# A change to a kernel

A Trainium2 kernel in raw Bass. Each change is traced through the code before it is run; then its result is given, and at the end why.

## The inputs

From the reference program:

~~~python
kernel_name = 'mk_lm_tower_d1_tok_ids1024_r4_fa41df'
~~~

The reference program's inputs, by name, type and shape:

~~~text
x: int32 [16, 256]
L0_tok_emb: float32 [8000, 256]
L0_tok_w_q: float32 [256, 256]
L0_tok_w_k: float32 [256, 256]
L0_tok_w_v: float32 [256, 256]
L0_tok_pos_enc: float32 [512, 256]
L0_attn_ln_w: float32 [256]
L0_attn_ln_b: float32 [256]
L0_attn_in_proj_w: float32 [1288, 256]
L0_attn_conv_w: float32 [768, 4]
L0_attn_conv_b: float32 [768]
L0_attn_dt_bias: float32 [8]
L0_attn_A_log: float32 [8]
L0_attn_D: float32 [8]
L0_attn_norm_w: float32 [512]
L0_attn_out_proj_w: float32 [256, 512]
L0_ffn_w_router: float32 [256, 8]
L0_ffn_w1: float32 [8, 256, 1024]
L0_ffn_w2: float32 [8, 1024, 256]
L0_ffn_bias: float32 [1, 1, 256]
~~~

## The kernel

This version passes the check below. Parts that the changes do not touch are left out, as marked.

~~~python
import concourse.bass as bass
from concourse import mybir
from contextlib import ExitStack
F32 = mybir.dt.float32
F32R = mybir.dt.float32r
BF16 = mybir.dt.bfloat16
I32 = mybir.dt.int32
U32 = mybir.dt.uint32
ALU = mybir.AluOpType
ACT = mybir.ActivationFunctionType
AX = mybir.AxisListType
P = 128
EPS = 1e-5
LOG_TERMS = [2 * c for c in (0.1401222997817208, 0.13999570405708373, 0.20010849539480854, 0.333332065661304)]
class Turn:
    def __init__(self, reg, shift=0):
        self.reg, self.shift = reg, shift
    def value(self, factor, rest):
        return self.reg * factor + (self.shift * factor + rest)
class Signal:
    def __init__(self, sem, steps=1, credit=0):
        self.sem, self.steps, self.credit = sem, steps, credit
    def __getitem__(self, p):
        return self.sem
    def now(self, r, p, step=None):
        step = self.steps if step is None else step
        return r.value(2 * self.steps, self.credit - 2 * self.steps + p * self.steps + step)
# ... lines 28 to 35 left out
    def now(self, r, p):
        return r.value(self.per_turn, self.credit)
# ... lines 38 to 40 left out
class Chain:
    def __init__(self, eng, sem, links, r=None, p=0, times=2):
        self.eng, self.sem, self.links, self.count = eng, sem, links, 0
        self.r, self.p, self.times = r, p, times
    def mark(self, ins):
        self.count += 1
        ins.then_inc(self.sem, 1)
        return self.count
    def wait(self, count=None):
        self.eng.wait_ge(self.sem, self.value(self.count if count is None else count))
    def value(self, count):
        if self.r is None:
            return count
        return self.r.value(self.times * self.links, (self.p - self.times) * self.links + count)
    def close(self):
        assert self.count == self.links, self.count
# ... lines 57 to 69 left out
def lm_block(nc, tokens, emb, w_qT, w_kT, w_v, pos_encT, ln_w, ln_b, in_wT, conv_w, conv_b, dt_bias, A_log,
# ... lines 71 to 73 left out
    VOCAB, DM = emb.shape
    KD = DM // P
    L = 2 * P
    NB = T // L
    PAIRS = NB // 2
    DI = out_wT.shape[0]
    NH = dt_bias.shape[1]
    HD = DI // NH
    KI = DI // P
    NS = P
    CC = DI + 2 * NS
    MC = CC // P
    TAPS = conv_w.shape[2]
    NE = w_router.shape[2]
    FF = w1.shape[1]
    KF = FF // P
    CAP = 2 * T // NE
    NSLOT = NE * CAP
    JS = CAP // P
    GW = 4 * P
    NG = CAP // GW
    ROW = slots_dram.shape[1]
    C_W0, C_E0, C_TOK = DM, DM + 2, DM + 3
    assert (L, KD, MC, NS, TAPS) == (256, 2, 6, 128, 4) and NH * P == 1024 and NE == 8 and HD * NH == 4 * P
    FRONT_LINKS, BACK_LINKS, RESIDUAL_LINKS, ROUTING_LINKS, MOE_LINKS, N_EARLY, N_SMALL = 29, 4, 4, 14, 3, 2, 10
    with ExitStack() as ctx:
        def sb(name, shape, dt=F32, c=ctx):
            return c.enter_context(nc.sbuf_tensor(name, shape, dt))
        def sem(name):
            return ctx.enter_context(nc.semaphore(name))
# ... lines 104 to 107 left out
        ident = sb("ident", [P, P])
# ... lines 109 to 112 left out
        W_IN = KD * in_wT.shape[1]
        staged = w_raw[:, :, :].rearrange("p w n -> p (w n)")
        w_in = staged[:, 0:W_IN].rearrange("p (k n) -> p k n", k=KD)
# ... lines 116 to 118 left out
        tri = fb("tri", [P, P])
# ... lines 120 to 129 left out
        w_in_hi = fb("w_in_hi", [P, KD, in_wT.shape[1]], F32R)
        w_in_lo = fb("w_in_lo", [P, KD, in_wT.shape[1]], F32R)
        w_dt = fb("w_dt", [P, KD, NH])
        w_out = fb("w_out", [P, KI, DM])
# ... lines 134 to 138 left out
        nw = fb("nw", [P, KI])
        dtb = fb("dtb", [P, NH])
        alog = fb("alog", [P, NH])
        neg_a = fb("neg_a", [P, NH])
# ... lines 143 to 160 left out
        hT = [t[:, :, :] for t in hn]
# ... lines 162 to 164 left out
        xc = pair("xc", [P, MC, L])
# ... lines 166 to 168 left out
        seg_hi, seg = shared(("seg_hi", [P, KD, NH, P], F32R), ("seg", [P, KD, NH, P]))
        seg_lo, y, yT = shared(("seg_lo", [P, KD, NH, P], F32R), ("y", [P, KD, DI]), ("yT", [P, KD, KI, P]))
        gm = pair("gm", [P, KD, P])
        bs = pair("bs", [P, NS])
# ... lines 173 to 176 left out
        rows = pair("rows", [P, KD, ROW])
# ... lines 178 to 185 left out
        a_hi = pair("a_hi", [P, KD, NH], F32R); a_lo = pair("a_lo", [P, KD, NH], F32R)
        ea = pair("ea", [P, NH]); edec = pair("edec", [P, NH])
# ... lines 188 to 207 left out
        ye = [eb(f"ye{q}", [P, JS, DM]) for q in range(2)]
# ... lines 209 to 212 left out
        w_slot = [eb(f"w_slot{q}", [P, JS]) for q in range(2)]
        tok_slot = [eb(f"tok_slot{q}", [P, JS], I32) for q in range(2)]
        second.close()
        bank = [[ctx.enter_context(nc.psum_tensor(f"bank{p}{i}", [P, 512], F32)) for i in range(4)]
                for p in range(2)]
# ... lines 218 to 227 stand in the diff
        s_below = sem("s_below")
        s_masks = sem("s_masks")
        s_mask0 = sem("s_mask0")
        s_prep = sem("s_prep")
        s_nega = sem("s_nega")
# ... lines 233 to 246 left out
        conv_done = signal("conv_done", 3); xc_ready = signal("xc_ready", 3)
        dty_ready = signal("dty_ready"); dtn_ready = signal("dtn_ready"); dtw_ready = signal("dtw_ready"); a_ready = signal("a_ready")
        seg_in = signal("seg_in", 2)
        z_psum = signal("z_psum", 2); sz_ready = signal("sz_ready", 2)
        btg_psum = signal("btg_psum"); bs_ready = signal("bs_ready"); gm_ready = signal("gm_ready")
# ... lines 252 to 257 left out
        y_ready = signal("y_ready", 2); ss_ready = signal("ss_ready")
        yT_psum = signal("yT_psum", 2); yT_ready = signal("yT_ready", 2)
        msq_ready = signal("msq_ready"); rms_ready = signal("rms_ready")
        out_psum = signal("out_psum"); h2_ready = signal("h2_ready", 1, 2)
# ... lines 262 to 287 left out
        y_psum = sem("y_psum")
        ye_ready = sem("ye_ready")
# ... lines 290 to 293 left out
        H_BANKS, Y0, CHUNKS = 4, 2 * JS, KF
        CHUNK = 2 * KD * FF // CHUNKS
        def run_experts(loop, turn):
            with loop(1, NE // 2) as r:
                turn(r, False)
            turn(NE // 2, True)
        def bc(ap, shape):
            return ap.to_broadcast(shape)
        GROUPS = (2, 0, 1)
# ... lines 303 to 316 stand in the diff
            sp.dma_start(wqk_in[:, 0, :, :], w_qT.rearrange("(k p) n -> p k n", p=P)).then_inc(s_qk, 16)
            sp.dma_start(wqk_in[:, 1, :, :], w_kT.rearrange("(k p) n -> p k n", p=P)).then_inc(s_qk, 16)
# ... lines 319 to 325 stand in the diff
                (dtb[:, :], bc(dt_bias, [P, NH])), (cw[:, :, :], conv_w), (cb[:, :], conv_b),
                (dskip[:, :], bc(D_skip, [P, NH])), (wr[:, :, :], w_router), (bias_b[:, :], bc(bias, [P, DM])),
            ]
            assert len(small) == N_SMALL
# ... lines 330 to 341 stand in the diff
            sp.dma_start(w_raw[:, 1, :].rearrange("p (k f) -> p k f", k=KF),
                         w2[0:FF, :].rearrange("(k p) f -> p k f", p=P)).then_inc(w_loaded, 16)
            with sp.Fori(1, PAIRS + 1) as reg:
                r = Turn(reg)
                for p in range(2):
                    sp.wait_ge(hb_ready[p], hb_ready.now(r, p))
                    sp.dma_start(out[bass.ds(r.value(2 * L, p * L - 2 * L), L), :]
                                 .rearrange("(k p) n -> p k n", p=P), hb[p][:, :, :]).then_inc(hb_stored[p], 16)
            for p in range(2):
                sp.wait_ge(scattered[p], 64 * PAIRS)
                sp.wait_ge(hb_stored[p], 16 * (PAIRS + 1))
            sp.wait_ge(s_dump, 16)
            sp.wait_ge(part_done, 1)
            def load_weights(e):
                sp.wait_ge(w1_split, e)
                sp.wait_ge(w2_split, e)
                sp.dma_start(w_raw[:, 0, :].rearrange("p (k f) -> p k f", k=KD),
                             w1[bass.ds(e * DM, DM), :].rearrange("(k p) f -> p k f", p=P)).then_inc(w_loaded, 16)
# ... lines 360 to 384 left out
        def _(pool):
# ... lines 386 to 420 left out
            for p in range(2):
                pool.sem_inc(hb_stored[p], hb_stored.credit)
# ... lines 423 to 440 stand in the diff
                take_tokens(p, r.value(2 * KD, KD * p))
                hold(pool, idx_ready[p], idx_ready.now(r, p))
                gather(p)
            def norm_roots(r, p):
# ... lines 445 to 450 left out
                g.tensor_scalar(hu_s[p][:, :], lnr[p][:, 0, :], 1.0, 1.0, ALU.mult, ALU.add).then_inc(hu_coef[p], 1)
            def segment_inputs(r, p, c):
                pool.wait_ge(a_ready[p], a_ready.now(r, p))
                for part, a_part in ((seg_hi, a_hi), (seg_lo, a_lo)):
                    ins = g.tensor_tensor(part[p][:, c, :, :], bc(tri[:, :].unsqueeze(1), [P, NH, P]),
                                          bc(a_part[p][:, c, :].unsqueeze(2).bitcast(F32), [P, NH, P]), ALU.mult)
                ins.then_inc(seg_in[p], 1)
# ... lines 458 to 463 left out
            def skip_x(r, p, c):
                pool.wait_ge(xs_ready[p], xs_ready.now(r, p, c + 1))
                g.tensor_tensor(xs[p][:, c, :].rearrange("p (h d) -> p h d", h=NH),
                                xs[p][:, c, :].rearrange("p (h d) -> p h d", h=NH),
                                bc(dskip[:, :].unsqueeze(2), [P, NH, HD]), ALU.mult).then_inc(skip_ready[p], 1)
            def gated_root(r, p):
                pool.wait_ge(msq_ready[p], msq_ready.now(r, p))
                g.tensor_tensor(rms[p][:, :], msq[p][:, :], neg_half[:, 0:KD], ALU.pow).then_inc(rms_ready[p], 1)
# ... lines 472 to 476 left out
            def with_bias(r, p):
                pool.wait_ge(hb_stored[p], hb_stored.before(r, p))
                pool.wait_ge(h2_ready[p], h2_ready.now(r, p))
                g.tensor_tensor(hb[p][:, :, :], h2[p][:, :, :], bc(bias_b[:, :].unsqueeze(1), [P, KD, DM]),
                                ALU.add).then_inc(hb_ready[p], 1)
            def describe_rows(t, p):
# ... lines 483 to 486 left out
                g.tensor_tensor(rows[p][:, :, C_W0:C_W0 + 2], top[p][:, :, 0:2],
                                bc(linv[p][:, :].unsqueeze(2), [P, KD, 2]), ALU.mult).then_inc(row_info[p], 1)
# ... lines 489 to 502 left out
            def half(p, f, b, t, nf, final=False):
                q = 1 - p
                if not f:
# ... lines 506 to 519 stand in the diff
                    return
                if b:
                    decayed_x(b, q)
                norm_roots(f, p)
                if b:
                    skip_x(b, q, 0)
# ... lines 526 to 540 stand in the diff
                segment_inputs(f, p, 0)
                if t:
                    free_rows(t, p)
                    with_bias(t, p)
# ... lines 545 to 554 left out
            def add_rows(n, q, j):
                hold(pool, ye_ready, n * JS + (2 + j + 1 - JS))
                g.indirect_dma_start(out, bass.IndirectOffsetOnAxis(ap=tok_slot[q][:, j:j + 1], axis=0),
                                     ye[q][:, j, :], None, compute_op=ALU.add).then_inc(added, 16)
# ... lines 559 to 570 left out
            def write_sums():
                pool.wait_ge(summed_up, 1)
                for j in range(JS):
                    if j >= JS // 2:
                        hold(pool, ye_ready, 2 + JS * (NE - 1) + j + 1)
                    g.indirect_dma_start(out, bass.IndirectOffsetOnAxis(ap=tok_slot[1][:, j:j + 1], axis=0),
                                         ye[1][:, j, :], None).then_inc(added, 16)
                    pool.wait_ge(added, 16 * (JS * (NE - 1) + j + 1))
                pool.sem_inc(expert_added, 1)
            def experts(r, last):
                add_results(r * 2 - 1, 0)
                if last:
                    pool.wait_ge(slot_info, NE)
# ... lines 584 to 588 left out
        @block.scalar
        def _(act):
            sc = nc.scalar
# ... lines 592 to 599 stand in the diff
                return t.rearrange("p a b -> p (a b)")
            def query_side(r, p):
                act.wait_ge(tT_psum[p], tT_psum.now(r, p))
                copy(flat(tT[p][:, :, :]), bank[p][1][:, :], tT_ready[p])
# ... lines 604 to 609 left out
            def normed(r, p):
                act.wait_ge(hu_coef[p], hu_coef.now(r, p))
                for c in range(KD):
                    ins = sc.activation(hn[p][:, c, :], bank[p][0][:, c * DM:(c + 1) * DM], ACT.Identity,
                                        scale=lnr[p][:, 1, c:c + 1], bias=shift[p][:, 1, c:c + 1])
                ins.then_inc(hn_ready[p], 1)
            def norm_2(t, p):
                act.wait_ge(nm2_ready[p], nm2_ready.now(t, p))
                act.wait_ge(rows_free[p], rows_free.before(t, p))
                for c in range(KD):
                    ins = sc.activation(rows[p][:, c, 0:DM], h2[p][:, c, :], ACT.Identity,
                                        scale=lr2[p][:, c:c + 1], bias=nm2[p][:, c:c + 1])
                ins.then_inc(v2_ready[p], 1)
            def residuals(r, p):
                for c in range(KD):
                    ins = sc.activation(hu[p][:, c, :], bank[p][0][:, c * DM:(c + 1) * DM], ACT.Identity,
                                        scale=hu_s[p][:, c:c + 1], bias=shift[p][:, 0, c:c + 1])
                ins.then_inc(hu_ready[p], 1)
            def mixer_input(r, p):
                act.wait_ge(hnT_psum[p], hnT_psum.now(r, p))
                for dst in (hT_hi, hT):
                    for k in range(KD):
                        ins = sc.activation(dst[p][:, k, :], bank[p][1][:, k * L:(k + 1) * L], ACT.Identity,
                                            scale=lnw[:, k:k + 1], bias=lnb[:, k:k + 1])
# ... lines 634 to 639 left out
            def last_tap(r, p, i):
                j = GROUPS[i]
                act.wait_ge(xbc_psum[p], xbc_psum.now(r, p, i + 1))
                for h in range(2):
                    m = 2 * j + h
                    ins = sc.activation(xc[p][:, m, :], bank[p][XBC_BANK[i]][:, h * L:(h + 1) * L], ACT.Identity,
                                        scale=cw[:, m, TAPS - 1:TAPS], bias=cb[:, m:m + 1])
                ins.then_inc(tap_ready[p], 1)
            def silu_conv(r, p, i):
                j = GROUPS[i]
                act.wait_ge(conv_done[p], conv_done.now(r, p, i + 1))
                both = flat(xc[p][:, 2 * j:2 * j + 2, :])
                copy(both, both, xc_ready[p], ACT.Silu)
# ... lines 653 to 658 stand in the diff
                copy(ea[p][:, :], bank[p][3][:, 3 * P:3 * P + NH], bs_ready[p], ACT.Exp)
            def decay(r, p, i):
# ... lines 661 to 670 left out
            def state(r, p):
                act.wait_ge(state_psum[p], state_psum.now(r, p))
                copy(st[p][:, :], bank[p][3][:, :], st_ready[p])
            def squares(r, p):
                act.wait_ge(y_ready[p], y_ready.now(r, p))
                for c in range(KD):
                    ins = sc.activation(sz[p][:, c, :], y[p][:, c, :], ACT.Square, accum_out=ss[p][:, c:c + 1])
                ins.then_inc(ss_ready[p], 1)
            def transposed_y(r, p, c):
                act.wait_ge(yT_psum[p], yT_psum.now(r, p, c + 1))
                copy(flat(yT[p][:, c, :, :]), bank[p][YT_BANK[c]][:, :], yT_ready[p])
# ... lines 682 to 684 left out
            def router_exp(t, p):
                act.wait_ge(lg_ready[p], lg_ready.now(t, p))
                copy(flat(le[p][:, :, :]), flat(lg[p][:, :, :]), le_ready[p], ACT.Exp)
            def half(p, f, b, t, nf, final=False):
                q = 1 - p
                if b and not f:
# ... lines 691 to 713 stand in the diff
                if f:
                    query_side(f, p)
                if b:
                    silu_conv(b, q, 1)
                    silu_z(b, q, 0)
                    silu_z(b, q, 1)
# ... lines 720 to 725 stand in the diff
                    norm_2(t, p)
                if b:
# ... lines 728 to 762 left out
            def high_weights(n, q, m):
                if m == 0:
                    act.wait_ge(w_loaded, n * 32)
                    act.wait_ge(y_psum, n * JS)
# ... lines 767 to 769 left out
            def experts(r, last):
                for g in range(2 * NG):
                    for m in range(KF):
# ... lines 773 to 775 left out
                        sc.activation(hf[m % 2][:, :], h_bank[i % H_BANKS][:, :], ACT.Gelu_apprx_tanh)\
                            .then_inc(hf_ready, 1)
                        sc.activation(h_hi[:, m, :], h_bank[i % H_BANKS][:, :], ACT.Gelu_apprx_tanh)\
# ... lines 779 to 784 stand in the diff
        @block.vector
        def _(dve):
# ... lines 787 to 791 left out
            prep = Chain(dve, s_prep, 0)
            dve.wait_ge(s_tok, 16)
            prep.mark(vc.tensor_scalar(tok_neg[:, :], tok_all[:, 0:N_TILES], 0.0, float(VOCAB), ALU.is_lt, ALU.mult))
            prep.wait()
            prep.mark(vc.tensor_tensor(tok_neg[:, :], tok_neg[:, :], tok_all[:, 0:N_TILES], ALU.add))
            prep.wait()
# ... lines 798 to 803 left out
            def embedded(r, p):
                dve.wait_ge(xT_psum[p], xT_psum.now(r, p))
                vc.scalar_tensor_tensor(out=flat(xT[p][:, :, :]), in0=bank[p][3][:, :], scalar=float(DM) ** 0.5,
# ... lines 807 to 816 stand in the diff
                routing = Chain(dve, routing_chain, ROUTING_LINKS, t, p)
                def norm_stats(ch, p, src, st6, mean_var):
                    for c in range(KD):
                        last = ch.mark(vc.bn_stats(st6[:, c, :], src[:, c, :]))
                    hold(dve, ch.sem, ch.value(last))
                    for c in range(KD):
                        last = ch.mark(vc.bn_aggr(mean_var[:, c, :], st6[:, c, :]))
                    ch.wait()
# ... lines 825 to 828 left out
                def scale_v(r, p):
                    dve.wait_ge(probs_ready[p], probs_ready.now(r, p))
                    front.mark(vc.reciprocal(rinv[p][:, :], rsum[p][:, :]))
                    front.wait()
# ... lines 833 to 885 left out
                def conv(r, p, i):
# ... lines 887 to 889 left out
                    for back in range(1, TAPS):
                        for h in range(2):
                            m = 2 * j + h
                            if done[h]:
                                front.wait(done[h])
# ... lines 895 to 900 left out
                            elif h == 1:
                                ins.then_inc(conv_done[p], 1)
                            if i < 2:
# ... lines 904 to 912 stand in the diff
                    vc.tensor_tensor(heads(xdt[p][:, c, :]), heads(bank[p][XS_BANK[c]][:, :]),
                                     bc(dt_[p][:, c, :].unsqueeze(2), [P, NH, HD]), ALU.mult).then_inc(xdt_ready[p], 1)
                def decay_scores(r, p, c):
# ... lines 916 to 918 left out
                    vc.tensor_tensor(seg[p][:, c, :, :], seg[p][:, c, :, :], bc(gm[p][:, c, :].unsqueeze(1), [P, NH, P]),
                                     ALU.mult).then_inc(m_ready[c][p], 1)
                def gated(r, p, c, last):
                    dve.wait_ge(sz_ready[p], sz_ready.now(r, p, c + 1))
                    back.wait(last)
                    vc.tensor_tensor(y[p][:, c, :], y[p][:, c, :], sz[p][:, c, :], ALU.mult).then_inc(y_ready[p], 1)
                def first_y(r, p):
                    dve.wait_ge(yd_psum[p], yd_psum.now(r, p, 1))
                    dve.wait_ge(skip_ready[p], skip_ready.now(r, p, 1))
                    own = back.mark(vc.tensor_tensor(y[p][:, 0, :], bank[p][YD_BANK[0]][:, :], xs[p][:, 0, :], ALU.add))
# ... lines 929 to 933 left out
                def second_y(r, p):
                    back.wait(carried_y.last)
                    dve.wait_ge(skip_ready[p], skip_ready.now(r, p, 2))
                    back.mark(vc.tensor_tensor(y[p][:, 1, :], y[p][:, 1, :], xs[p][:, 1, :], ALU.add))
                    back.wait()
                    dve.wait_ge(yd_psum[p], yd_psum.now(r, p))
                    own = back.mark(vc.tensor_tensor(y[p][:, 1, :], bank[p][YD_BANK[1]][:, :], y[p][:, 1, :], ALU.add))
                    gated(r, p, 1, own)
                def mean_square(r, p):
# ... lines 943 to 950 stand in the diff
                    for c in range(KD):
                        ins = vc.scalar_tensor_tensor(out=h2[p][:, c, :], in0=bank[p][0][:, c * DM:(c + 1) * DM],
# ... lines 953 to 963 stand in the diff
                    routing.mark(vc.tensor_reduce(lmax[p][:, :], logits, AX.X, ALU.max, negate=True))
                    routing.wait()
                    vc.tensor_tensor(lg[p][:, :, :], logits, bc(lmax[p][:, :].unsqueeze(2), [P, KD, NE]), ALU.add)\
                        .then_inc(lg_ready[p], 1)
                def router_top(t, p):
                    dve.wait_ge(le_ready[p], le_ready.now(t, p))
                    summed = routing.mark(vc.tensor_reduce(lsum[p][:, :], le[p][:, :, :], AX.X, ALU.add))
                    for c in range(KD):
                        last = routing.mark(vc.max(top[p][:, c, :], le[p][:, c, :]))
                    routing.wait(summed)
                    routing.mark(vc.reciprocal(linv[p][:, :], lsum[p][:, :]))
                    hold(dve, routing.sem, routing.value(last))
                    for c in range(KD):
                        routing.mark(vc.max_index(topi[p][:, c, :], top[p][:, c, :], le[p][:, c, :]))
                    routing.wait()
                    routing.mark(vc.tensor_copy(topf[p][:, :, :], topi[p][:, :, 0:2]))
                    routing.wait()
# ... lines 981 to 986 left out
                def slots_of(t, p):
                    dve.wait_ge(pos_psum[p], pos_psum.now(t, p))
                    dve.wait_ge(slot_ready[p], slot_ready.before(t, p))
                    vc.tensor_tensor(ohp[p][:, :, :, :], oh[p][:, :, :, :],
                                     bc(bank[p][3][:, CHOICES:CHOICES + KD * NE].rearrange("p (c e) -> p c e", c=KD)
                                        .unsqueeze(2), [P, KD, 2, NE]), ALU.mult).then_inc(pos_taken[p], 1)
# ... lines 993 to 995 left out
                    routing.wait(summed)
# ... lines 997 to 999 left out
                    routing.wait(kept)
# ... lines 1001 to 1003 left out
                    routing.wait(placed)
                    vc.tensor_scalar(slot[p][:, :], sl[p][:, :], float(NSLOT), None, ALU.add).then_inc(slot_ready[p], 1)
                def count_choices(p):
                    for c in range(KD):
                        routing.mark(vc.tensor_tensor(oh_sum[:, :], oh_sum[:, :], ohs[p][:, c, :], ALU.add))
# ... lines 1009 to 1027 stand in the diff
                    routing.close()
                    return
# ... lines 1030 to 1036 stand in the diff
                    times_dt(b, q, 0)
# ... lines 1038 to 1043 stand in the diff
                    times_dt(b, q, 1)
                if t:
                    router_top(t, p)
# ... lines 1047 to 1094 left out
            def experts(r, last):
# ... lines 1096 to 1111 left out
                def split_x(g):
                    dve.wait_ge(xeT_psum, r * (2 * NG) + (g + 1 - 2 * NG))
                    for k in range(KD):
                        vc.tensor_copy(xe_hi[g % 2][:, k, :], x_bank[k][:, :]).then_inc(x_half, 1)
                    for k in range(KD):
                        dve.wait_ge(x_half, r * (2 * NG * KD) + (g * KD + k + 1 - 2 * NG * KD))
# ... lines 1118 to 1120 left out
                def split_h(g):
                    for m in range(KF):
                        i = KF * g + m
                        dve.wait_ge(hhi_ready, r * PER_TURN + (H_BANKS + i + 1 - PER_TURN))
                        vc.tensor_tensor(h_lo[:, m, :], hf[m % 2][:, :], h_hi[:, m, :].bitcast(F32), ALU.subtract)\
# ... lines 1126 to 1132 stand in the diff
                        if last and g == 2 * NG - 1 and n == 0:
                            dve.wait_ge(fetched[1], 16 * (JS // 2))
                        dve.wait_ge(y_psum, r * (2 * JS) + (Y0 + 4 * g + n + 1 - 2 * JS))
# ... lines 1136 to 1142 left out
                        ins.then_inc(ye_ready, 1)
# ... lines 1144 to 1165 left out
        def _(pe):
            te = nc.tensor
            def keep_clock(spare, times):
                for _ in range(times):
                    te.matmul(bank[spare][1][:, 0:P], ident[:, :], ident[:, :], start=True, stop=True)
# ... lines 1171 to 1182 left out
            def to_xT(r, p):
                pe.wait_ge(gathered[p], gathered.before(r, p))
                transposes(p, 3, [xg[p][:, c, k * P:(k + 1) * P] for k in range(KD) for c in range(KD)])\
                    .then_inc(xT_psum[p], 1)
            def half(p, f, b, t, nf, final=False):
# ... lines 1188 to 1200 left out
                def scores(r, p):
# ... lines 1202 to 1207 left out
                def attend(r, p):
# ... lines 1209 to 1219 left out
                def project(p, dst, transposed, k, tokens_, columns, first_, last_):
                    h_hi_, h_lo_ = (t[:, k, tokens_] for t in (hT_hi[p], hT_lo[p]))
                    w_hi_, w_lo_ = (t[:, k, columns] for t in (w_in_hi, w_in_lo))
                    pairs_ = ((h_hi_, w_hi_), (h_hi_, w_lo_), (h_lo_, w_hi_))
                    for n, (h_, w_) in enumerate(pairs_):
                        ins = te.matmul(dst, *((w_, h_) if transposed else (h_, w_)), start=first_ and n == 0,
# ... lines 1226 to 1232 stand in the diff
                            ins = te.matmul(bank[p][1][:, c * NH:(c + 1) * NH], hT[p][:, k, c * P:(c + 1) * P],
                                            w_dt[:, k, :], start=(k == 0), stop=(k == KD - 1))
# ... lines 1235 to 1250 left out
                def project_z(r, p, c):
                    pe.wait_ge(conv_done[p], conv_done.now(r, p, c + 1))
                    for k in range(KD):
# ... lines 1254 to 1273 stand in the diff
                        pe.wait_ge(sz_ready[p], sz_ready.now(r, p, 2))
                    if i == 3:
# ... lines 1276 to 1305 left out
                def from_state(r, p):
                    pe.wait_ge(st_ready[p], st_ready.now(r, p))
                    pe.wait_ge(decay_ready[p], decay_ready.now(r, p))
                    te.matmul(bank[p][2][:, :], xc[p][:, KI + 1, P:2 * P], st[p][:, :], start=True, stop=True)\
                        .then_inc(yo_psum[p], 1)
                def to_yT(r, p, c):
# ... lines 1312 to 1325 stand in the diff
                        pe.wait_ge(v_ready[p], v_ready.now(f, p))
                    transposes(p, 2, [rows[p][:, c, k * P:(k + 1) * P] for k in range(KD) for c in range(KD)])\
                        .then_inc(v2T_psum[p], 1)
                def route(t, p):
                    pe.wait_ge(v2T_ready[p], v2T_ready.now(t, p))
                    for c in range(KD):
                        for k in range(KD):
                            ins = te.matmul(bank[p][3][:, c * NE:(c + 1) * NE], v2T[p][:, k, c * P:(c + 1) * P],
                                            wr[:, k, :], start=(k == 0), stop=(k == KD - 1))
                    ins.then_inc(logit_psum[p], 1)
                def choices_before(t, p):
                    pe.wait_ge(ohs_ready[p], ohs_ready.now(t, p))
                    for c in range(KD):
# ... lines 1339 to 1342 left out
                        ins = te.matmul(dst, ones_b[:, :], oh_sum[:, :], start=False, stop=True)
                    ins.then_inc(pos_psum[p], 1)
                q = 1 - p
# ... lines 1346 to 1376 stand in the diff
                    keep_clock(p, LAST["v2T"])
                    to_v2T(t, p)
                    keep_clock(p, LAST["route"])
# ... lines 1380 to 1390 left out
                if not b:
                    keep_clock(q, FILL["scores"])
# ... lines 1393 to 1399 stand in the diff
                if b:
                    segment_sums(b, q, 0)
# ... lines 1402 to 1433 left out
                if nf:
                    if b:
                        pe.wait_ge(yT_ready[q], yT_ready.now(b, q, 1))
# ... lines 1437 to 1440 left out
                    to_yT(b, q, 1)
                if f:
# ... lines 1443 to 1450 stand in the diff
            run_batches(te.Fori, half, PAIRS)
            keep_clock(0, 38)
            pe.wait_ge(part_done, 1)
            pe.sem_inc(y_psum, Y0)
# ... lines 1455 to 1458 left out
            def experts(r, last):
                def turn_x(g):
                    q, half_ = g // NG % 2, g % NG
                    loaded = xe_loaded[half_]
                    pe.wait_ge(loaded[q], loaded.now(Turn(r, g // (2 * NG)), q))
                    pe.wait_ge(xe_split, r * (2 * NG) + (1 + g - 2 * NG))
# ... lines 1465 to 1553 left out
~~~

## The check

Each version is built for the chip and then run in the instruction-level simulator with its race detector on. The run must end, and the outputs must be finite and agree with the reference within bounds. A version can fail by a data race, a semaphore race, a deadlock, NaN or inf, wrong values, a read of memory that it has not written, or a refusal by the build. The simulator fills memory that was never written with NaN and refuses most reads of bytes that still belong to an earlier tile.

## Change 1, to the kernel above

~~~diff
--- before.py
+++ after.py
@@ -218,10 +218,11 @@
         s_qk = sem("s_qk")
         s_early = sem("s_early")
         s_small = sem("s_small")
-        s_win = sem("s_win")
+        s_win = [sem(f"s_win{k}") for k in range(KD)]
         s_wout = sem("s_wout")
         w_out_ready = sem("w_out_ready")
         w_in_split = sem("w_in_split")
+        w_in_low0 = sem("w_in_low0")
         s_tok = sem("s_tok")
         hold.counts = {nc.vector.engine: sem("dve_held"), nc.gpsimd.engine: sem("pool_held")}
         s_clamped = sem("s_clamped")
@@ -303,14 +304,14 @@
         XBC_BANK, Z_BANK, SEG_BANK = (2, 0, 3), (2, 0), (1, 3, 0, 2)
         CHOICES = KD * NE
         XS_BANK, YD_BANK, YT_BANK = (2, 1), (1, 0), (3, 1)
-        FILL = dict(t=3, scores=2, attend=5, hT=18, dt=8)
-        DRAIN = dict(state=2, seg0=3, seg1=2, seg2=2, own=2, yT0=2, yT1=2, out=2)
+        FILL = dict(t=4, scores=4, attend=7, hT=30, dt=12)
+        DRAIN = dict(rows=2, seg0=2, rows1=8, state=6, yT1=5, out=4)
         LAST = dict(v2T=19, route=2, choices=8)
         PER_TURN = 2 * NG * KF
         h_bank = bank[0]
         x_bank = bank[1][0:2]
         y_bank = bank[1][2:4]
-        block = ctx.enter_context(nc.Block())
+        block = ctx.enter_context(nc.Block(no_gpsimd_drain=True))
         @block.sync
         def _(sp):
             sp.dma_start(tok_all[:, 0:N_TILES], tokens).then_inc(s_tok, 16)
@@ -319,7 +320,8 @@
             sp.dma_start(posT[:, :, :], pos_encT).then_inc(s_early, 16)
             sp.dma_start(wv[:, :, :], w_v.rearrange("(k p) n -> p k n", p=P)).then_inc(s_early, 16)
             sp.wait_ge(gathered[0], gathered.per_turn)
-            sp.dma_start(w_in[:, :, :], in_wT.rearrange("(k p) n -> p k n", p=P)).then_inc(s_win, 16)
+            for k in range(KD):
+                sp.dma_start(w_in[:, k, :], in_wT[k * P:(k + 1) * P, :]).then_inc(s_win[k], 16)
             sp.dma_start(w_out[:, :, :], out_wT.rearrange("(k p) n -> p k n", p=P)).then_inc(s_wout, 16)
             small = [
                 (lnw[:, :], ln_w), (lnb[:, :], ln_b), (alog[:, :], bc(A_log, [P, NH])), (nw[:, :], norm_w),
@@ -330,12 +332,15 @@
             for dst, src in small:
                 sp.dma_start(dst, src).then_inc(s_small, 16)
             sp.wait_ge(s_template, 1)
-            sp.wait_ge(s_win, 16)
+            for loaded in s_win:
+                sp.wait_ge(loaded, 16)
             sp.wait_ge(s_wout, 16)
             sp.dma_start(slots_dram.rearrange("(n p) c -> p n c", p=P),
                          zero_row[:, :].unsqueeze(1).to_broadcast([P, NSLOT // P, ROW])).then_inc(s_fill, 16)
             sp.dma_start(out[T:T + P, :], zero_row[:, 0:DM]).then_inc(s_dump, 16)
-            sp.wait_ge(w_in_split, 4)
+            sp.wait_ge(w_in_split, KD + 1)
+            sp.wait_ge(w_in_low0, 1)
+            sp.wait_ge(w_out_ready, 1)
             sp.wait_ge(s_wqk, 1)
             sp.dma_start(w_raw[:, 0, :].rearrange("p (k f) -> p k f", k=KD),
                          w1[0:DM, :].rearrange("(k p) f -> p k f", p=P)).then_inc(w_loaded, 16)
@@ -423,18 +428,18 @@
             pool.sem_inc(rows_free.sem, rows_free.credit)
             pool.sem_inc(tok_next.sem, tok_next.credit)
             pool.wait_ge(s_masks, 1)
-            pool.wait_ge(s_win, 16)
+            for k in range(KD):
+                pool.wait_ge(s_win[k], 16)
+                g.tensor_copy(w_in_hi[:, k, :], w_in[:, k, :]).then_inc(w_in_split, 1)
             g.tensor_copy(w_dt[:, :, :], w_in[:, :, DI + CC:])
-            for k in range(KD):
-                g.tensor_copy(w_in_hi[:, k, :], w_in[:, k, :]).then_inc(w_in_split, 1)
-            for k in range(KD):
-                pool.wait_ge(w_in_split, 1 + k)
-                g.tensor_tensor(w_in_lo[:, k, :], w_in[:, k, :], w_in_hi[:, k, :].bitcast(F32), ALU.subtract)\
-                    .then_inc(w_in_split, 1)
-            pool.wait_ge(s_wout, 16)
-            pool.wait_ge(s_small, 16 * N_SMALL)
-            g.tensor_tensor(w_out[:, :, :], w_out[:, :, :], bc(nw[:, :].unsqueeze(2), [P, KI, DM]), ALU.mult)\
-                .then_inc(w_out_ready, 1)
+            pool.wait_ge(w_in_split, KD)
+            g.tensor_tensor(w_in_lo[:, 1, :], w_in[:, 1, :], w_in_hi[:, 1, :].bitcast(F32), ALU.subtract)\
+                .then_inc(w_in_split, 1)
+            def scale_w_out():
+                pool.wait_ge(s_wout, 16)
+                pool.wait_ge(s_small, 16 * N_SMALL)
+                g.tensor_tensor(w_out[:, :, :], w_out[:, :, :], bc(nw[:, :].unsqueeze(2), [P, KI, DM]), ALU.mult)\
+                    .then_inc(w_out_ready, 1)
             def gather_next(r, p):
                 hold(pool, xT_psum[p], xT_psum.now(r, p))
                 hold(pool, gathered[p], gathered.before(r, p))
@@ -506,14 +511,16 @@
                     if b:
                         decayed_x(b, q)
                         skip_x(b, q, 0)
+                        skip_x(b, q, 1)
+                        pool.wait_ge(y_ready[q], y_ready.now(b, q))
+                        with_bias(Turn(b.reg, b.shift - 1), q)
                         second_root(t, p)
-                        skip_x(b, q, 1)
+                        gated_root(b, q)
                         with_bias(t, p)
                         describe_rows(t, p)
-                        gated_root(b, q)
                         second_root(b, q)
+                        with_bias(b, q)
                     else:
-                        with_bias(t, p)
                         describe_rows(t, p)
                     scatter_rows(t, p)
                     free_rows(t, p)
@@ -526,15 +533,15 @@
                     skip_x(b, q, 1)
                 if not final:
                     gather_next(f, p)
+                if not b:
+                    scale_w_out()
                 if t:
                     describe_rows(t, p)
                     scatter_rows(t, p)
                 if not nf:
                     segment_inputs(f, p, 0)
                     gated_root(b, q)
-                    segment_inputs(f, p, 1)
                     free_rows(t, p)
-                    with_bias(t, p)
                     return
                 if b:
                     gated_root(b, q)
@@ -592,8 +599,6 @@
             act.wait_ge(s_wqk, 1)
             sc.activation(wqk[:, :, :].rearrange("p k n -> p (k n)"), bank[0][0][:, :], ACT.Copy,
                           scale=float(DM) ** -0.5).then_inc(s_wqk, 1)
-            act.wait_ge(s_small, 16 * N_SMALL)
-            sc.activation(neg_a[:, :], alog[:, :], ACT.Exp).then_inc(s_nega, 1)
             def copy(dst, src, signal_, func=ACT.Copy, **kw):
                 sc.activation(dst, src, func, **kw).then_inc(signal_, 1)
             def flat(t):
@@ -653,6 +658,13 @@
             def silu_z(r, p, c):
                 act.wait_ge(z_psum[p], z_psum.now(r, p, c + 1))
                 copy(sz[p][:, c, :], bank[p][Z_BANK[c]][:, :], sz_ready[p], ACT.Silu)
+            def state_copy(r, p):
+                act.wait_ge(btg_psum[p], btg_psum.now(r, p))
+                sc.activation(bs[p][:, :], bank[1 - p][3][:, 0:NS], ACT.Copy)
+                copy(ea[p][:, :], bank[1 - p][3][:, 3 * P:3 * P + NH], bs_ready[p])
+            def carry_exp(r, p):
+                act.wait_ge(bs_ready[p], bs_ready.now(r, p))
+                sc.activation(ea[p][:, :], ea[p][:, :], ACT.Exp)
             def state_inputs(r, p):
                 act.wait_ge(btg_psum[p], btg_psum.now(r, p))
                 sc.activation(bs[p][:, :], bank[p][3][:, 0:NS], ACT.Copy)
@@ -691,23 +703,24 @@
                     silu_conv(b, q, 0)
                     silu_conv(b, q, 1)
                     silu_z(b, q, 0)
+                    silu_z(b, q, 1)
                     silu_conv(b, q, 2)
-                    silu_z(b, q, 1)
-                    state_inputs(b, q)
+                    state_copy(b, q)
                     x_rows(b, q, 0)
                     decay(b, q, 0)
                     decay(b, q, 1)
                     end_decay(b, q)
                     x_rows(b, q, 1)
+                    carry_exp(b, q)
                     decay(b, q, 2)
                     decay(b, q, 3)
                     state(b, q)
+                    transposed_y(b, q, 0)
+                    transposed_y(b, q, 1)
+                    squares(b, q)
                     norm_2(t, p)
                     transposed_rows(t, p)
-                    transposed_y(b, q, 0)
                     router_exp(t, p)
-                    transposed_y(b, q, 1)
-                    squares(b, q)
                     return
                 if b:
                     silu_conv(b, q, 0)
@@ -720,6 +733,9 @@
                     silu_conv(b, q, 2)
                 if f:
                     score_exps(f, p)
+                if f and not b:
+                    act.wait_ge(s_small, 16 * N_SMALL)
+                    sc.activation(neg_a[:, :], alog[:, :], ACT.Exp).then_inc(s_nega, 1)
                 if b:
                     state_inputs(b, q)
                 if t:
@@ -779,6 +795,12 @@
                             .then_inc(hhi_ready, 1)
                         if g % NG == NG - 1 and not (last and g // NG):
                             high_weights(r * 2 + g // NG, 1 - g // NG, m)
+                    if last and g == 2 * NG - 2:
+                        for j in (2, 3):
+                            act.wait_ge(ye_ready, 2 + JS * (NE - 1) + j)
+                            act.wait_ge(y_psum, Y0 + JS * (NE - 1) + j + 1)
+                            sc.activation(ye[1][:, j, :], y_bank[j % 2][:, 0:DM], ACT.Copy,
+                                          scale=w_slot[1][:, j:j + 1]).then_inc(ye_ready, 1)
             for m in range(CHUNKS):
                 high_weights(1, 0, m)
             run_experts(sc.Fori, experts)
@@ -807,10 +829,9 @@
                                         in1=flat(posT[:, :, :]), op0=ALU.mult, op1=ALU.add).then_inc(xT_ready[p], 1)
             dve.wait_ge(s_early, 16 * N_EARLY)
             embedded(Turn(1), 0)
-            dve.wait_ge(s_small, 16 * N_SMALL)
-            dve.wait_ge(s_nega, 1)
-            prep.mark(vc.tensor_scalar(neg_a[:, :], neg_a[:, :], -1.0, None, ALU.mult))
-            prep.wait()
+            dve.wait_ge(w_in_split, 1)
+            vc.tensor_tensor(w_in_lo[:, 0, :], w_in[:, 0, :], w_in_hi[:, 0, :].bitcast(F32), ALU.subtract)\
+                .then_inc(w_in_low0, 1)
             def half(p, f, b, t, nf, final=False):
                 front = Chain(dve, front_chain, FRONT_LINKS, f, p)
                 back = Chain(dve, back_chain, BACK_LINKS, b, 1 - p)
@@ -904,9 +925,15 @@
                                 softplus(r, p, 2 * (TAPS - 1) * i + 2 * (back - 1) + h)
                     if i == 1:
                         softplus(r, p, 4 * (TAPS - 1))
-                def mask_scores(r, p):
+                def segment_inputs(r, p, part, a_part):
+                    dve.wait_ge(a_ready[p], a_ready.now(r, p))
+                    ins = vc.tensor_tensor(part[p][:, 1, :, :], bc(tri[:, :].unsqueeze(1), [P, NH, P]),
+                                           bc(a_part[p][:, 1, :].unsqueeze(2).bitcast(F32), [P, NH, P]), ALU.mult)
+                    if part is seg_lo:
+                        ins.then_inc(seg_in[p], 1)
+                def mask_scores(r, p, where):
                     dve.wait_ge(bs_ready[p], bs_ready.now(r, p))
-                    vc.tensor_tensor(gm[p][:, :, :], bank[p][3][:, P:3 * P].rearrange("p (c l) -> p c l", c=KD),
+                    vc.tensor_tensor(gm[p][:, :, :], bank[where][3][:, P:3 * P].rearrange("p (c l) -> p c l", c=KD),
                                      bc(tri[:, :].unsqueeze(1), [P, KD, P]), ALU.mult).then_inc(gm_ready[p], 1)
                 def times_dt(r, p, c):
                     dve.wait_ge(xs_ready[p], xs_ready.now(r, p, c + 1))
@@ -943,8 +970,7 @@
                     dve.wait_ge(ss_ready[p], ss_ready.now(r, p))
                     vc.tensor_scalar(msq[p][:, :], ss[p][:, :], 1.0 / DI, EPS, ALU.mult, ALU.add)\
                         .then_inc(msq_ready[p], 1)
-                def residual(r, p):
-                    own = Chain(dve, residual_chain, RESIDUAL_LINKS, r, p)
+                def residual_sum(r, p):
                     dve.wait_ge(out_psum[p], out_psum.now(r, p))
                     dve.wait_ge(rms_ready[p], rms_ready.now(r, p))
                     dve.wait_ge(hu_ready[p], hu_ready.now(r, p))
@@ -953,11 +979,16 @@
                                                       scalar=rms[p][:, c:c + 1], in1=hu[p][:, c, :],
                                                       op0=ALU.mult, op1=ALU.add)
                     ins.then_inc(h2_ready[p], 1)
+                def residual_norm(r, p):
+                    own = Chain(dve, residual_chain, RESIDUAL_LINKS, r, p)
                     hold(dve, h2_ready[p], h2_ready.now(r, p))
                     norm_stats(own, p, h2[p], stats2[p], mv2[p])
                     vc.tensor_scalar(lm2[p][:, :], mv2[p][:, :, 0], -1.0, None, ALU.mult)
                     vc.tensor_scalar(lv2[p][:, :], mv2[p][:, :, 1], EPS, None, ALU.add).then_inc(lv2_ready[p], 1)
                     own.close()
+                def residual(r, p):
+                    residual_sum(r, p)
+                    residual_norm(r, p)
                 def router_in(t, p):
                     dve.wait_ge(logit_psum[p], logit_psum.now(t, p))
                     logits = bank[p][3][:, 0:KD * NE].rearrange("p (c e) -> p c e", c=KD)
@@ -1009,19 +1040,22 @@
                         routing.wait()
                 q = 1 - p
                 if b and not f:
-                    mask_scores(b, q)
+                    mask_scores(b, q, p)
+                    segment_inputs(b, q, seg_hi, a_hi)
                     times_dt(b, q, 0)
+                    segment_inputs(b, q, seg_lo, a_lo)
                     decay_scores(b, q, 0)
-                    residual(t, p)
                     times_dt(b, q, 1)
                     decay_scores(b, q, 1)
+                    residual_sum(t, p)
                     first_y(b, q)
                     carried_y(b, q)
                     second_y(b, q)
+                    residual_norm(t, p)
+                    mean_square(b, q)
+                    residual(b, q)
                     router_in(t, p)
                     router_top(t, p)
-                    mean_square(b, q)
-                    residual(b, q)
                     slots_of(t, p)
                     count_choices(p)
                     back.close()
@@ -1030,7 +1064,7 @@
                 if f:
                     query_max(f, p)
                 if b:
-                    mask_scores(b, q)
+                    mask_scores(b, q, q)
                 if f:
                     scale_v(f, p)
                 if b:
@@ -1038,6 +1072,11 @@
                     decay_scores(b, q, 0)
                 if f:
                     norm_1(f, p)
+                if f and not b:
+                    dve.wait_ge(s_small, 16 * N_SMALL)
+                    dve.wait_ge(s_nega, 1)
+                    prep.mark(vc.tensor_scalar(neg_a[:, :], neg_a[:, :], -1.0, None, ALU.mult))
+                    prep.wait()
                 if t:
                     router_in(t, p)
                 if b:
@@ -1126,7 +1165,7 @@
                             .then_inc(hlo_ready, 1)
                 def weigh(g):
                     q, half = g // NG, g % NG
-                    for n in range(4):
+                    for n in range(2 if last and g == 2 * NG - 2 else 4):
                         if half == NG - 1 and n >= 2 and not (last and q):
                             low_weights(r * 2 + q, 1 - q, n - 2, (w1_split, w2_split)[n - 2])
                         j = 4 * half + n
@@ -1226,7 +1265,8 @@
                                         stop=last_ and n == 2)
                     return ins
                 def project_dt(r, p):
-                    pe.wait_ge(w_in_split, 4)
+                    pe.wait_ge(w_in_split, KD + 1)
+                    pe.wait_ge(w_in_low0, 1)
                     pe.wait_ge(hT_ready[p], hT_ready.now(r, p))
                     for c in range(KD):
                         for k in range(KD):
@@ -1254,20 +1294,22 @@
                         ins = project(p, bank[p][Z_BANK[c]][:, :], False, k, slice(c * P, (c + 1) * P), slice(0, DI),
                                       k == 0, k == KD - 1)
                     ins.then_inc(z_psum[p], 1)
-                def state_inputs(r, p):
+                def state_inputs(r, p, where):
                     pe.wait_ge(xc_ready[p], xc_ready.now(r, p, 1))
-                    pe.wait_ge(conv_done[p], conv_done.now(r, p, 3))
+                    if where == p:
+                        pe.wait_ge(conv_done[p], conv_done.now(r, p, 3))
                     pe.wait_ge(a_ready[p], a_ready.now(r, p))
-                    te.transpose(bank[p][3][:, 0:P], xc[p][:, KI, 0:P], ident[:, :])
+                    te.transpose(bank[where][3][:, 0:P], xc[p][:, KI, 0:P], ident[:, :])
                     for c in range(KD):
-                        te.matmul(bank[p][3][:, (c + 1) * P:(c + 2) * P], xc[p][:, KI, c * P:(c + 1) * P],
+                        te.matmul(bank[where][3][:, (c + 1) * P:(c + 2) * P], xc[p][:, KI, c * P:(c + 1) * P],
                                   xc[p][:, KI + 1, c * P:(c + 1) * P], start=True, stop=True)
-                    te.matmul(bank[p][3][:, 3 * P:3 * P + NH], tri[:, :], a_[p][:, 1, :], start=True, stop=True)\
+                    te.matmul(bank[where][3][:, 3 * P:3 * P + NH], tri[:, :], a_[p][:, 1, :], start=True, stop=True)\
                         .then_inc(btg_psum[p], 1)
                 def segment_sums(r, p, i):
                     c, half = i // 2, i % 2
                     pe.wait_ge(seg_in[p], seg_in.now(r, p, c + 1))
                     if i == 1:
+                        pe.wait_ge(conv_done[p], conv_done.now(r, p, 3))
                         pe.wait_ge(bs_ready[p], bs_ready.now(r, p))
                         pe.wait_ge(gm_ready[p], gm_ready.now(r, p))
                     if i == 2:
@@ -1312,14 +1354,18 @@
                     pe.wait_ge(y_ready[p], y_ready.now(r, p, c + 1))
                     transposes(p, YT_BANK[c], [y[p][:, c, k * P:(k + 1) * P] for k in range(KI)])\
                         .then_inc(yT_psum[p], 1)
+                def project_rows(r, p, c):
+                    pe.wait_ge(w_out_ready, 1)
+                    pe.wait_ge(yT_ready[p], yT_ready.now(r, p, c + 1))
+                    for k in range(KI):
+                        ins = te.matmul(bank[p][0][:, c * DM:(c + 1) * DM], yT[p][:, c, k, :], w_out[:, k, :],
+                                        start=(k == 0), stop=(k == KI - 1))
+                    if c == KD - 1:
+                        ins.then_inc(out_psum[p], 1)
                 def project_out(r, p):
-                    pe.wait_ge(w_out_ready, 1)
                     pe.wait_ge(yT_ready[p], yT_ready.now(r, p))
                     for c in range(KD):
-                        for k in range(KI):
-                            ins = te.matmul(bank[p][0][:, c * DM:(c + 1) * DM], yT[p][:, c, k, :], w_out[:, k, :],
-                                            start=(k == 0), stop=(k == KI - 1))
-                    ins.then_inc(out_psum[p], 1)
+                        project_rows(r, p, c)
                 def to_v2T(t, p):
                     pe.wait_ge(v2_ready[p], v2_ready.now(t, p))
                     if f:
@@ -1346,31 +1392,29 @@
                 if b and not f:
                     project_z(b, q, 0)
                     project_z(b, q, 1)
-                    keep_clock(p, DRAIN["state"])
-                    state_inputs(b, q)
+                    state_inputs(b, q, p)
+                    keep_clock(p, DRAIN["rows"])
                     x_to_rows(b, q, 0)
                     keep_clock(p, DRAIN["seg0"])
                     segment_sums(b, q, 0)
-                    keep_clock(p, DRAIN["seg1"])
                     segment_sums(b, q, 1)
+                    keep_clock(p, DRAIN["rows1"])
                     x_to_rows(b, q, 1)
-                    keep_clock(p, DRAIN["seg2"])
                     segment_sums(b, q, 2)
                     segment_sums(b, q, 3)
+                    keep_clock(p, DRAIN["state"])
                     chunk_state(b, q)
-                    keep_clock(p, DRAIN["own"])
                     own_chunk(b, q, 0)
-                    to_v2T(t, p)
                     from_state(b, q)
-                    keep_clock(p, DRAIN["own"])
                     own_chunk(b, q, 1)
-                    keep_clock(p, DRAIN["yT0"])
                     to_yT(b, q, 0)
-                    route(t, p)
-                    keep_clock(p, DRAIN["yT1"])
+                    pe.wait_ge(y_ready[q], y_ready.now(b, q))
+                    project_rows(b, q, 0)
                     to_yT(b, q, 1)
                     keep_clock(p, DRAIN["out"])
-                    project_out(b, q)
+                    project_rows(b, q, 1)
+                    to_v2T(t, p)
+                    route(t, p)
                     choices_before(t, p)
                     return
                 if not f:
@@ -1393,7 +1437,7 @@
                 if f:
                     scores(f, p)
                 if b:
-                    state_inputs(b, q)
+                    state_inputs(b, q, q)
                     x_to_rows(b, q, 0)
                 if f:
                     values(f, p)
@@ -1443,8 +1487,8 @@
                     project_channels(f, p, 2)
                 if b:
                     project_out(b, q)
+            to_xT(Turn(1), 0)
             keep_clock(1, 2)
-            to_xT(Turn(1), 0)
             pe.wait_ge(s_wqk, 2)
             pe.wait_ge(s_early, 16 * N_EARLY)
             pe.wait_ge(s_below, 1)
~~~

### Trace

1. The hunks, in diff order:
- `s_win` becomes one semaphore per k, and `w_in_low0` is new.
- The fill counts change, and the block gets `no_gpsimd_drain=True`.
- SP loads `w_in` in KD pieces and waits on `w_in_split` KD+1, `w_in_low0` and `w_out_ready`.
- Pool prologue: the high parts come first, then `w_dt`, then the low part of k=1. `scale_w_out` moves into the first half.
- Pool drain: the order changes, and one `with_bias` moves from the last fed half into the drain. `segment_inputs(f, p, 1)` is removed from Pool's last fed half.
- ACT: `neg_a` moves, `state_copy` and `carry_exp` are new, the drain is reordered, and two `ye` slices are weighed on ACT.
- DVE: the low part of k=0, `segment_inputs` on DVE for c=1, `mask_scores(where)`, the residual split in two, a new drain order, and `neg_a` moved.
- PE: `state_inputs(where)`, a `conv_done` wait moved, `project_rows`, a new drain order, and `to_xT` first.

2. Prologue. Can a wait on `w_in_split` be met by the wrong engine? Only Pool increments it: KD = 2 for the high parts, then 1 for the low part, so 3 in all. DVE waits for 1, which means high k=0 is written, and `s_win[0]` stands behind it. DVE's own result goes on the separate `w_in_low0`. `project_dt` waits for 3 and for `w_in_low0` 1. The copy to `w_dt` lies on Pool before the third increment. SP reloads `w_raw` only after both, so the staged reads are covered.

3. `scale_w_out` waits on `s_wout` and on `s_small` 160. SP issues those DMAs before it waits on `w_out_ready`, so no cycle appears. `project_rows` keeps the wait on `w_out_ready`.

4. `neg_a`: ACT waits on `s_small` and increments `s_nega`. DVE waits on both after `norm_1` in the `f and not b` half. The a values come from `softplus` inside `conv`, later in the front chain. The exact place of the first ACT use of `lnw` is left out.

5. The drain indices. The last fed half has p=1, b at 0 and t at 1 (turn PAIRS-1). The drain half has p=0, q=1, b = (PAIRS, 1) and t = (PAIRS, 0). The moved call `with_bias(Turn(b.reg, b.shift - 1), q)` names (PAIRS-1, 1), the batch that was dropped. It reads `h2[1]`, which `residual(b, q)` later overwrites. That write waits on `rms_ready[q]`, which Pool's `gated_root(b, q)` raises after the moved `with_bias`. The overwrite is ordered.

6. `state_inputs(b, q, p)` writes `bank[0][3]`. Its earlier user is `yT` c=0 of batch (PAIRS, 0), and PE already waited on `yT_ready` in `project_out` of the half before. Later `route(t, p)` writes the same bank. `segment_sums` i=1 has waited on `bs_ready` and `gm_ready`, so both readers are finished. The dropped `conv_done` 3 guards `bank[q][3]`, and `SEG_BANK[1]` = 3 is its next writer, behind the moved wait.

7. `carry_exp` rewrites `ea` with no signal of its own. ACT issues `state` after it, `st_ready` follows, and `from_state` waits on that before `yo_psum`. The Trainium skill's PSUM page describes ScalarE's queue as strict FIFO, so this path covers a reader behind `yo_psum`. The body of `carried_y` is left out.

8. `project_rows(b, q, 0)` writes `bank[q][0]`, which holds `yd` of c=1. PE waits for the full `y_ready` first, and `second_y` has read the bank by then. ACT runs `transposed_y` 0, then 1, then `squares`. PE's `to_yT(1)` needs only `yT_ready` 1 in front of it, so the order moves on. DVE's `residual(b, q)` needs `gated_root`, which Pool runs before `describe_rows`. No cycle.

9. The `ye` slices on ACT. Do ACT and DVE increments of `ye_ready` mix? ACT waits for the two DVE slices, then adds j=2 and j=3. DVE's next slice needs `y_psum` of g = 2·NG-1. That needs `h_hi` of that g, which ACT makes after its two `ye` instructions. The increments are ordered by the visible dataflow. Where PE places hidden and output matmuls is left out.

10. `seg_in`, declared with 2 steps. For batch (PAIRS, 1), let B be the value before it. Pool runs `segment_inputs(f, p, 0)` in the last fed half, and its `ins.then_inc(seg_in[p], 1)` raises one step. The second step now comes from DVE in the drain: `if part is seg_lo: ins.then_inc(seg_in[p], 1)`. PE's `segment_sums(b, q, 0)` waits with `seg_in.now(r, p, c + 1)`, that is B+1. Either increment can give B+1. Does anything put Pool's first?

11. DVE's waits before that increment are these. `mask_scores` waits on `bs_ready`, which leads to ACT's `state_copy`, to `btg_psum`, to PE's `xc_ready` and `a_ready`. `segment_inputs` waits on `a_ready`. `times_dt(b, q, 0)` waits on `xs_ready`, behind PE's `x_to_rows(0)`, which is before PE's `seg_in` wait. None visibly comes from Pool after its c=0 products.

12. Could an earlier Pool signal carry the order? In the last fed half Pool issues `norm_roots`, `skip_x`, gather, describe and scatter before `segment_inputs(f, p, 0)`, so their signals prove nothing about it. What follows it is `gated_root(b, q)`, raising `rms_ready[0]`, and `free_rows`. DVE waits on that `rms_ready` in `residual_sum(t, p)`, which the new order places after both `segment_inputs` and both `decay_scores`. ACT meets `rows_free` only in `norm_2`, after `state_copy`. No printed line orders the two increments.

13. Effect: if Pool is late, DVE's c=1 step satisfies B+1 and PE reads `seg_hi`/`seg_lo` of c=0 too early. In ordinary timing Pool is probably earlier, since it needs little beyond `a_ready` and its own queue, so values would come out right. The wait nevertheless can be met by different increments.

14. Weighing. Placement, banks and drain order hold on the printed lines. The one open place is `seg_in[1]` in the drain, raised by two engines with a wait between the two steps. The forecast is a semaphore race, met at PE's first segment sums of the drain. Doubt remains because an ordering wait might stand in a left-out line.

Verdict before the run: it fails with a semaphore race (chance of passing: 36 in 100).

### Result

The version failed with a semaphore race.

~~~text
SemaphoreRace: DVE (I-3010) increments semaphore 152:seg_in from 31 to 32 and is not ordered after PE (I-4824)'s wait for it >= 31, which can be met by Pool (I-605) (incremented it to 31) and also by this update: on hardware the wait may pass after either.
~~~

## Trying a fix

Step 10 found this race, with steps 11 to 13: Pool's I-605 raises `seg_in` to 31, PE's I-4824 waits for 31, and DVE's I-3010 raises it to 32. DVE must wait for Pool's step; a wait in `segment_inputs`, before the `seg_lo` product, supplies that order.

~~~diff
--- before.py
+++ after.py
@@ -928,4 +928,6 @@
                 def segment_inputs(r, p, part, a_part):
                     dve.wait_ge(a_ready[p], a_ready.now(r, p))
+                    if part is seg_lo:
+                        dve.wait_ge(seg_in[p], seg_in.now(r, p, 1))
                     ins = vc.tensor_tensor(part[p][:, 1, :, :], bc(tri[:, :].unsqueeze(1), [P, NH, P]),
                                            bc(a_part[p][:, 1, :].unsqueeze(2).bitcast(F32), [P, NH, P]), ALU.mult)
~~~

DVE waits for the same first step that PE waits for. Only Pool can supply it, so DVE's increment follows the counted one and the race closes. Pool's product belongs to the last fed half and visibly needs nothing from DVE's drain half, so a deadlock is unlikely. The remaining risk is a second fault in the reordered drain or on `ye_ready`, where two engines also increment and some waits are left out. Chance of passing: 80 in 100.

The patched version passed the check.

The run confirms that this one wait closes the race; the patched version was not run on a chip. The patch cures the fault and keeps the move to DVE. It gives up the overlap of DVE's `seg_lo` product with Pool's c=0 products. "DVE must wait for Pool's step" is too strong: order after PE's wait would also be safe. No run tested the `ye_ready` hunk alone.

## Why change 1 failed

For a wait for at least a count, an increment that it did not count is safe when ordered after the wait, or after the increments that it counted. This one was ordered after neither. The rule shows in the message and in the run that passed. Before the change Pool raised both steps of `seg_in` in its own order, so the lower count meant that the c=0 products were done.

The Trainium skill's overview says that engines run in parallel and synchronize only through semaphores, so a late Pool on a chip would let PE read unfinished `seg_hi`/`seg_lo` of c=0. Likely rare in timing; not run.

The trace in hindsight. The forecast was right. Steps 10 to 12 decided it and hold: two engines raise `seg_in`, and no printed DVE wait before the increment reaches back to Pool's c=0 products. B is 30 for this batch.

Step 12 counts a gather that stands under `if not final:`; whether it runs in the last fed half is not printed, and the argument does not need it. Step 7 left the body of `carried_y` open, step 4 the place of ACT's first use of `lnw`, and step 9 PE's expert order; all three rest on left-out lines. The patched version differs from the failing one only by the added wait, and its pass means that the simulator's check found no fault there. Step 14's doubt about an unseen ordering wait is settled by the message: there was none.

To carry over. When one of a semaphore's several steps moves to another engine, check that the new engine's increment is ordered after the earlier step or after the wait for it, since a wait for the lower count can otherwise be met by either.
